# A change to a kernel

A Trainium2 kernel in raw Bass. Each change is traced through the code before it is run; then its result is given, and at the end why.

## The inputs

From the reference program:

~~~python
kernel_name = 'mk_adaln_d1_jaxref_r4_345ef3'
~~~

The reference program's inputs, by name, type and shape:

~~~text
L0_attn_x: float32 [16, 512, 256]
L0_attn_w_qkv: float32 [256, 768]
L0_attn_w_proj: float32 [256, 256]
L0_attn_b_proj: float32 [256]
L0_ffn_router_weight: float32 [16, 256]
L0_ffn_router_bias: float32 [16]
L0_ffn_w_gate: float32 [16, 128, 256]
L0_ffn_w_up: float32 [16, 128, 256]
L0_ffn_w_down: float32 [16, 256, 128]
L0_c: float32 [16, 256]
L0_wmod: float32 [256, 1536]
~~~

## The kernel

This version passes the check below. Parts that the changes do not touch are left out, as marked.

~~~python
from contextlib import ExitStack
import numpy as np
import concourse.bass as bass
from concourse import mybir
ALU = mybir.AluOpType
ACT = mybir.ActivationFunctionType
F32 = mybir.dt.float32
F32R = mybir.dt.float32r
BF16 = mybir.dt.bfloat16
AX_X = mybir.AxisListType.X
P = 128
BATCH, SEQ, DIM = 16, 512, 256
HEADS, HD = 16, 16
EXPERTS, INNER = 16, 128
GROUPS, TOP_GROUPS, TOP_K = 4, 2, 4
ROUTED_SCALE = 2.5
EPS = 1e-5
TILES = SEQ // P
KC = DIM // P
PAIRS = HEADS // 2
STRIP = 64
MROW = 48
OG = 4
SCALE = HD ** -0.5
NEG = -1e9
S_FILLS = 7
# ... lines 27 to 39 stand in the diff
    def at(self, b, k):
        return b * self.per + k
def wait(eng, signal, b, k):
    value = signal.at(b, k)
    if isinstance(value, int) and value <= 0:
        return
    eng.wait_ge(signal.sem, value)
def wait_apart(eng, signal, b, k, passed):
    wait(eng, signal, b, k)
    eng.sem_inc(passed.sem, 1)
def build(nc, x, wqkv, wproj, bproj, rw, rbias, wex, ct, wmod, cosq, sinq, tril_bias, ident, pick, out):
    with ExitStack() as ctx:
        def sb(name, shape, dt=F32):
            return ctx.enter_context(nc.sbuf_tensor(name, shape, dt))
# ... lines 54 to 60 left out
        w_part = [sb(n, [P, EXPERTS, EXPERT_W], F32R) for n in ("w_high", "w_low")]
# ... lines 62 to 64 left out
        idn = sb("idn", [P, P])
# ... lines 66 to 72 left out
        x_in = sb("x_in", [P, TILES, DIM])
        x1 = sb("x1", [P, TILES, DIM])
        x1_prev = sb("x1_prev", [P, TILES, DIM])
        h2_part = [sb(n, [P, KC, SEQ], F32R) for n in ("h2_high", "h2_low")]
# ... lines 77 to 80 left out
        OT = sb("OT", [P, HEADS // OG, SEQ])
# ... lines 82 to 88 left out
        cT = sb("cT", [2 * EXPERTS, SEQ], F32R)
# ... lines 90 to 92 left out
        mv = sb("mv", [P, TILES, 2])
        vare = sb("vare", [P, TILES])
# ... lines 95 to 101 stand in the diff
        QS, KS = stacks[:, 0], stacks[:, 1]
        flat = probs[:, :, :].rearrange("p a n -> p (a n)")
        h1T = flat[:, 0:KC * SEQ].rearrange("p (c n) -> p c n", c=KC)
        onT = flat[:, KC * SEQ:2 * KC * SEQ].rearrange("p (c n) -> p c n", c=KC)
        h2T = onT
        R = flat[:, 0:KC * SEQ].rearrange("p (i n) -> p i n", i=16)
        w_mod = [flat[:, 0:6 * DIM], OT[:, :, :].rearrange("p g n -> p (g n)")[:, 0:6 * DIM]]
        c_sb, c_e, c_d, c_r, c_s = (flat[:, 6 * DIM + i * 32:6 * DIM + i * 32 + 32] for i in range(5))
        gfin = flat[0:BATCH, 6 * DIM + 160:9 * DIM + 160].rearrange("p (t n) -> p t n", t=3)
        g16, sg16 = work[0:BATCH, 0, :], work[0:BATCH, 1, :]
        b16 = o_tok[0:BATCH, 0, :]
        stage = [t[:, :, :].rearrange("p t d -> p (t d)")[:, 0:EXPERT_W] for t in (x1, x1_prev)]
        ps_s = ps("ps_s", [P, 2, SEQ])
        ps_t = ps("ps_t", [P, 2, SEQ])
        ps_o = ps("ps_o", [P, SEQ])
# ... lines 117 to 119 left out
        gate_dram = nc.dram_tensor("gate_dram", (BATCH, 3, DIM), F32).ap()
# ... lines 121 to 123 left out
        expert_in = [signal(f"expert_in{i}", 0) for i in range(2)]
        w_high_done = signal("w_high_done", 0)
        w_low_done = signal("w_low_done", 0)
        setup_v = signal("setup_v", 0)
# ... lines 128 to 131 left out
        gates_out = signal("gates_out", 0)
# ... lines 133 to 153 left out
        exp_done = signal("exp_done", HEADS * T_FILLS)
# ... lines 155 to 158 left out
        h2_high = signal("h2_high", KC)
        h2_low = signal("h2_low", KC)
# ... lines 161 to 164 left out
        stack_ready = signal("stack_ready", 4 * TILES)
# ... lines 166 to 173 left out
        ln2 = signal("ln2", 4)
# ... lines 175 to 177 left out
        o_tok_ready = signal("o_tok_ready", TILES)
# ... lines 179 to 188 left out
        rstd2 = signal("rstd2", 1)
        out_ready = signal("out_ready", 2)
        ve_passed = signal("ve_passed", 0)
        po_passed = signal("po_passed", 0)
        LAST = BATCH - 1
        def every_batch(eng, first, middle, last):
            first(0)
            with eng.Fori(1, LAST) as b:
                middle(b)
# ... lines 198 to 204 stand in the diff
            def dram_x(b):
                return x[b].rearrange("(t p) d -> p t d", p=P)
            def gate_rows(b, lo, hi):
                src = gate_dram[b, lo:hi, :]
                return bass.AP(src.tensor, src.offset, [[0, P], [DIM, hi - lo], [1, DIM]]) if isinstance(b, int) \
                    else gate_dram[bass.ds(b, 1), lo:hi, :].broadcast_to([P, hi - lo, DIM])
            sp.dma_start(x_in[:], dram_x(0)).then_inc(x_loaded.sem, 16)
            sp.dma_start(c_sb, ct).then_inc(mod_in.sem, 16)
            for c in range(KC):
                sp.dma_start(w_mod[c], wmod[:, c, :]).then_inc(mod_in.sem, 16)
            sp.dma_start(b16, bproj.broadcast_to([BATCH, DIM])).then_inc(mod_in.sem, 16)
            sp.dma_start(idn[:], ident).then_inc(consts_in.sem, 16)
            sp.dma_start(cos_t[:], cosq).then_inc(consts_in.sem, 16)
            sp.dma_start(sin_t[:], sinq).then_inc(consts_in.sem, 16)
            sp.dma_start(mask[:], tril_bias).then_inc(consts_in.sem, 16)
            sp.dma_start(pick_f[:], pick).then_inc(consts_in.sem, 16)
            sp.dma_start(rb[:], rbias.broadcast_to([P, EXPERTS])).then_inc(consts_in.sem, 16)
# ... lines 222 to 236 stand in the diff
                wait(sp, stored, b - 1, 32)
                sp.dma_start(x1_prev[:], x1[:]).then_inc(prev_copied.sem, 16)
                wait(sp, y_ready, b - 1, 2)
                sp.dma_start(gate_b[:], gate_rows(b, 1, 2).rearrange("p o d -> p (o d)")).then_inc(gateb_loaded.sem, 16)
            def store(b):
                dst = out[b].rearrange("(t p) d -> p t d", p=P)
                for f in range(2):
                    wait(sp, out_ready, b, f + 1)
                    sp.dma_start(dst[:, 2 * f:2 * f + 2, :], x1_prev[:, 2 * f:2 * f + 2, :]).then_inc(stored.sem, 16)
            def batch(b, moe, more):
                if more:
                    wait(sp, h1_tr, b, KC)
                    wait(sp, h2_tr, b - 1, KC)
                    sp.dma_start(x_in[:], dram_x(b + 1)).then_inc(x_loaded.sem, 16)
# ... lines 251 to 256 stand in the diff
                sp.dma_start(gates[:, 1, :], gate_rows(b, 2, 3).rearrange("p o d -> p (o d)")).then_inc(gates_loaded.sem, 16)
                if moe:
                    store(b - 1)
            every_batch(sp, lambda b: batch(b, False, True), lambda b: batch(b, True, True),
# ... lines 261 to 263 left out
            sp.wait_ge(stored.sem, 32 * BATCH)
        @block.tensor
        def _(pe):
            mm = nc.tensor.matmul
            def fill_s(b, p, k):
# ... lines 269 to 346 left out
            def unit(b, u):
                gate(b, u)
                up(b, u)
                if u:
                    down(b, u - 1)
            def attention(b, moe):
                m = b - 1
                for p in range(PAIRS):
# ... lines 355 to 387 left out
                    if moe:
                        down(m, u[1] - 1)
# ... lines 390 to 398 stand in the diff
                for c in range(KC):
                    bank = ps_s[:, c, :]
                    for t in range(TILES):
                        ins = nc.tensor.transpose(bank[:, t * P:(t + 1) * P], x_in[:, t, c * P:(c + 1) * P], idn[:])
                    ins.then_inc(h1_tr.sem, 1)
            def qkv(b, t):
                if t == 0:
                    wait(pe, h1_ready, b, KC)
                wait(pe, roped, b, t)
                wait(pe, v_ready, b, t)
                hT = [h1T[:, c, t * P:(t + 1) * P] for c in range(KC)]
                for c in range(KC):
                    mm(ps_s[:, 0, :], hT[c], w_qkv[:, c, 0:2 * DIM], start=c == 0, stop=c == KC - 1)
                at = (t % 2) * DIM
# ... lines 413 to 424 stand in the diff
                    bank, src = ps_t[:, f % 2, :], (QS, KS)[k // 2]
                    for j in range(4):
                        p = 4 * (k % 2) + j
                        ins = nc.tensor.transpose(
                            bank[:, j * P:(j + 1) * P], src[:, 2 * p:2 * p + 2, :].rearrange("p h r -> p (h r)"), idn[:])
                    ins.then_inc(stack_tr.sem, 1)
# ... lines 431 to 443 stand in the diff
                    for c in range(KC):
                        at = (t % 2) * DIM + c * P
                        ins = nc.tensor.transpose(ps_o[:, at:at + P], o_tok[:, t, c * P:(c + 1) * P], idn[:])
                    if t % 2:
                        ins.then_inc(on_tr.sem, 1)
            def project(b, f):
                wait(pe, on_ready, b, f + 1)
                for t in (2 * f, 2 * f + 1):
                    for c in range(KC):
                        ins = mm(ps_o[:, (t % 2) * DIM:(t % 2 + 1) * DIM], onT[:, c, t * P:(t + 1) * P],
                                 w_proj[:, c, :], start=c == 0, stop=c == KC - 1)
                ins.then_inc(proj_done.sem, 1)
            def h2_transposes(b, c):
                if c == 0:
                    wait(pe, ln2, b, 4)
                wait(pe, h2_ready, b, c)
                for t in range(TILES):
                    ins = nc.tensor.transpose(ps_o[:, t * P:(t + 1) * P], x_in[:, t, c * P:(c + 1) * P], idn[:])
                ins.then_inc(h2_tr.sem, 1)
            def logits(b):
                wait(pe, h2_ready, b, KC)
                for t in range(TILES):
                    for c in range(KC):
                        ins = mm(ps_o[:, t * EXPERTS:(t + 1) * EXPERTS], h2T[:, c, t * P:(t + 1) * P],
                                 w_router[:, c, :], start=c == 0, stop=c == KC - 1)
                ins.then_inc(logits_done.sem, 1)
            def weight_transposes(b):
                wait(pe, router, b, ROUTER_STEPS)
                for t in range(TILES):
                    ins = nc.tensor.transpose(ps_o[0:2 * EXPERTS, t * P:(t + 1) * P], cs[:, t, :], idn[:])
                ins.then_inc(c_tr.sem, 1)
            def tail(b, moe, more):
                n, m = b + 1, b - 1
                def tail_unit(u):
                    if moe:
                        unit(m, UNITS - IN_TAIL + u)
                if more:
                    wait(pe, s_used, b, PAIRS * S_FILLS)
# ... lines 482 to 536 stand in the diff
            for i, (a, col) in enumerate([(1, 0), (1, 1), (0, 0), (0, 1), (4, 0), (4, 1), (3, 0), (3, 1)]):
                for c in range(KC):
# ... lines 539 to 542 left out
            for i, a in enumerate((2, 5)):
                for c in range(KC):
                    ins = mm(ps_o[0:BATCH, i * DIM:(i + 1) * DIM], scT[:, c, :], w_mod[c][:, a * DIM:(a + 1) * DIM],
                             start=c == 0, stop=c == KC - 1)
            ins.then_inc(setup_t.sem, 1)
            pe.wait_ge(consts_in.sem, 96)
            pe.wait_ge(weights_in.sem, 48)
# ... lines 550 to 556 stand in the diff
            pe.wait_ge(setup_v.sem, 11)
            def batch(b, moe, more):
# ... lines 559 to 566 left out
        def _(ac):
            def copy(dst, src):
                return nc.scalar.activation(dst, src, ACT.Copy)
            def exps(b, h, k):
                f = h * T_FILLS + k
# ... lines 572 to 577 stand in the diff
            def high(b, u):
                wait(ac, a_ready, b, u + 1)
                if u >= 2:
                    wait(ac, d_done, b, u - 1)
                else:
                    wait(ac, d_done, b - 1, UNITS)
                copy(a_part[0][:, u % 2, :], act[:, u % 2, :]).then_inc(a_high_done.sem, 1)
            def tanh(b, u):
                wait(ac, g_done, b, u + 1)
                if u >= 2:
                    wait(ac, a_low_done, b, u - 1)
                else:
                    wait(ac, a_low_done, b - 1, UNITS)
                nc.scalar.activation(act[:, u % 2, :], ps_g[:, 0:HALF], ACT.Tanh, scale=0.5).then_inc(tanh_done.sem, 1)
            def unit(b, u):
                if u:
                    high(b, u - 1)
                tanh(b, u)
            def o_out(b, g):
# ... lines 597 to 602 stand in the diff
                    u = after_pair(p)
# ... lines 604 to 609 stand in the diff
                        o_out(b, (2 * p - 1) // OG)
# ... lines 611 to 621 stand in the diff
                wait(ac, pv_done, b - 1, HEADS)
                for c in range(KC):
                    wait(ac, h1_tr, b, c + 1)
                    nc.scalar.activation(h1T[:, c, :], ps_s[:, c, :], ACT.Identity,
                                         scale=modA[:, c:c + 1], bias=modA[:, 2 + c:3 + c]).then_inc(h1_ready.sem, 1)
            def v_out(b, t):
                wait(ac, qkv_done, b, t + 1)
                wait(ac, pv_done, b - 1, HEADS)
                copy(V[:, t, :, 0:HD], ps_s[:, 1, (t % 2) * DIM:(t % 2 + 1) * DIM].rearrange("p (h d) -> p h d", d=HD))\
                    .then_inc(v_ready.sem, 1)
            def round_qk(b, t):
                wait(ac, rope_sum, b, t + 1)
                wait(ac, stack_tr, b, 4 * t)
                if t == 0:
                    wait(ac, o_tr, b - 1, TILES)
                src = work[:, 0, :].rearrange("p (s h d) -> p s h d", s=2, d=HD)
                for i, (dst, step) in enumerate(((QS, 2), (KS, 1))):
# ... lines 639 to 646 stand in the diff
                        wait(ac, t_filled, b - 1, HEADS * T_FILLS)
                    dst = (QT, KT)[k // 2][:, 4 * (k % 2):4 * (k % 2) + 4, t * P:(t + 1) * P]
                    copy(dst, ps_t[:, f % 2, :].rearrange("p (j n) -> p j n", j=4)).then_inc(stack_ready.sem, 1)
            def on_out(b, f):
                wait(ac, on_tr, b, f + 1)
                src = ps_o[:].rearrange("p (t c n) -> p c t n", t=2, c=KC)
                dst = onT[:, :, 2 * f * P:(2 * f + 2) * P].rearrange("p c (t n) -> p c t n", t=2)
                copy(dst, src).then_inc(on_ready.sem, 1)
            def h2_out(b, c):
                if c == 0:
                    wait(ac, mod_b, b, 1)
                    wait(ac, proj_done, b, 2)
                wait(ac, h2_tr, b, c + 1)
                nc.scalar.activation(h2T[:, c, :], ps_o[:], ACT.Identity,
                                     scale=modB[:, c:c + 1], bias=modB[:, 2 + c:3 + c]).then_inc(h2_ready.sem, 1)
# ... lines 662 to 666 left out
            def tail(b, moe, more):
                n, m = b + 1, b - 1
                def tail_high(u):
                    if moe:
                        high(m, UNITS - IN_TAIL + u)
                def tail_tanh(u):
                    if moe:
                        tanh(m, UNITS - IN_TAIL + u)
# ... lines 675 to 677 left out
                tail_tanh(0)
                tail_high(0)
                tail_tanh(1)
                if more:
                    v_out(n, 0)
# ... lines 683 to 736 stand in the diff
                copy(cT[:], ps_o[0:2 * EXPERTS, :]).then_inc(ct_ready.sem, 1)
            ac.wait_ge(mod_in.sem, 64)
            nc.scalar.activation(c_e, c_sb, ACT.Exp, scale=-1.0).then_inc(setup_a.sem, 1)
            ac.wait_ge(setup_p.sem, 5)
            ac.wait_ge(gates_out.sem, 16)
            h1_out(0)
# ... lines 743 to 752 stand in the diff
            every_batch(ac, lambda b: batch(b, False, True), lambda b: batch(b, True, True),
                        lambda b: batch(b, True, False))
            for u in range(UNITS):
                unit(LAST, u)
            high(LAST, UNITS - 1)
        @block.vector
        def _(ve):
            tt, ts, stt = nc.vector.tensor_tensor, nc.vector.tensor_scalar, nc.vector.scalar_tensor_tensor
            def row_max(b, p, k):
                f = p * S_FILLS + k
                wait_apart(ve, s_filled, b, f + 1, ve_passed)
                h = 2 * p + k // 3
                for qt, at in (((3, 0),), ((2, 0),), ((0, 0), (1, 2 * P)))[k % 3]:
                    n = (qt + 1) * P
                    ins = nc.vector.tensor_tensor_reduce(
                        out=ps_s[:, f % 2, at:at + n], in0=ps_s[:, f % 2, at:at + n], in1=mask[:, SEQ - n:SEQ], scale=1.0,
                        scalar=-3.0e38, op0=ALU.add, op1=ALU.max, accum_out=mmax[:, h, qt:qt + 1])
                ins.then_inc(s_used.sem, 1)
            def maxima(b, p):
                wait(ve, s_used, b, p * S_FILLS + 6)
                wait(ve, s_filled, b, p * S_FILLS)
                src = mmax[:, 2 * p:2 * p + 2, :]
                dst = mt[:, :, :].rearrange("p t (h r) -> p h t r", h=2)
                high, low = dst[:, :, :, MROW:MROW + 1], dst[:, :, :, MROW + 1:MROW + 2]
                src = src.unsqueeze(3)
# ... lines 778 to 802 left out
            def unit(b, u):
                gate_tanh(b, u)
                weigh(b, u)
                gate_up(b, u)
# ... lines 807 to 815 left out
            def norm(b, src, dst, sig, rs, first):
                if first:
# ... lines 818 to 825 left out
                    ts(vare[:], mv[:, :, 1], EPS, None, ALU.add).then_inc(sig.sem, 1)
                else:
                    wait(ve, rs, b, 1)
                    for t in range(TILES):
                        ins = ts(dst[:, t, :], src[:, t, :], mv[:, t, 0:1], rstd[:, t:t + 1], ALU.subtract, ALU.mult)
                    ins.then_inc(sig.sem, 1)
            def norm1(b, first):
                if first:
# ... lines 834 to 839 stand in the diff
                    if p + 1 < PAIRS:
                        for k in ks:
                            row_max(b, p + 1, k)
                for p in range(PAIRS):
                    u = after_pair(p)
# ... lines 845 to 850 stand in the diff
                    reds(4)
# ... lines 852 to 856 left out
                    if moe:
# ... lines 858 to 868 stand in the diff
                        norm1(b + 1, False)
# ... lines 870 to 875 left out
            def first_scores(b, k0):
                for k in range(k0, S_FILLS - 1):
                    row_max(b, 0, k)
                maxima(b, 0)
                maxima_in(b, 0)
# ... lines 881 to 883 left out
                return mods[:, bass.ds(b, 1), lo:lo + 4].rearrange("p o n -> p (o n)")
# ... lines 885 to 891 stand in the diff
                   lin[:, t % 2, :].unsqueeze(2).broadcast_to([P, HEADS, HD]), ALU.mult).then_inc(o_tok_ready.sem, 1)
            def rope(b, t):
                wait(ve, qkv_done, b, t + 1)
                wait(ve, low_ready, b, t)
                wait(ve, rounded, b, 2 * t)
                wait(ve, rope_sum, b, t)
                src = ps_s[:, 0, :].rearrange("p (h s d) -> p h s d", s=2, d=HD // 2)
                c = work[:, 1, :].rearrange("p (h s d) -> p h s d", s=2, d=HD // 2)
                full = [P, 2 * HEADS, 2, HD // 2]
                tt(work[:, 0, :].rearrange("p (g d) -> p g d", d=HD // 2),
                   ps_s[:, 0, :].rearrange("p (g d) -> p g d", d=HD // 2),
                   cos_t[:, t:t + 1, :].broadcast_to([P, 4 * HEADS, HD // 2]), ALU.mult)
                tt(c, src[:, :, ::-1, :], sin_t[:, t:t + 1, :, :].broadcast_to(full), ALU.mult).then_inc(roped.sem, 1)
            def low_qk(b, t):
                wait(ve, rounded, b, 2 * t + 2)
                src = work[:, 0, :].rearrange("p (s h d) -> p s h d", s=2, d=HD)
                tt(QS[:, :, HD:2 * HD].bitcast(F32R), src[:, 0], QS[:, :, 0:HD], ALU.subtract)
                tt(KS[:, :, 2 * HD:3 * HD].bitcast(F32R), src[:, 1], KS[:, :, 0:HD], ALU.subtract)\
                    .then_inc(low_ready.sem, 1)
            def residual(b, f):
# ... lines 912 to 916 left out
                tt(view, view, gates[:, 1:2, :].broadcast_to([P, 2, DIM]), ALU.add).then_inc(xg_add.sem, 1)
# ... lines 918 to 920 left out
                tt(t1, ps_o[:].rearrange("p (t d) -> p t d", t=2), gates[:, 0:1, :].broadcast_to([P, 2, DIM]),
                   ALU.mult).then_inc(ga_mul.sem, 1)
# ... lines 923 to 932 stand in the diff
                    k[0] += 1
                    ins.then_inc(router.sem, 1)
                    then(ve, router, b, k[0])
                G = GROUPS
                r = [R[:, i, :] for i in range(16)]
                te = lambda i: R[:, i, :].rearrange("p (t e) -> p t e", t=TILES)
# ... lines 939 to 956 left out
                elif part == 1:
# ... lines 958 to 971 left out
                    ts(pen, chosen, -1.0, -NEG, ALU.add, ALU.mult)
                    step(tt(r[4].rearrange("p (x o) -> p x o", o=G), r[3].rearrange("p (x o) -> p x o", o=G), four4(chosen), ALU.mult))
                    step(tt(r[5].rearrange("p (x o) -> p x o", o=G), r[4].rearrange("p (x o) -> p x o", o=G), four4(pen), ALU.add), lambda *a: wait_apart(*a, ve_passed))
                    for t in range(TILES):
# ... lines 976 to 999 stand in the diff
            def tail(b, moe, more):
                n, m = b + 1, b - 1
                def units(*us):
                    if moe:
                        for u in us:
# ... lines 1005 to 1058 stand in the diff
            ve.wait_ge(setup_v.sem, 1)
            nc.vector.reciprocal(c_r, c_d).then_inc(setup_v.sem, 1)
            ve.wait_ge(setup_v.sem, 2)
            tt(c_s, c_r, c_sb, ALU.mult).then_inc(setup_v.sem, 1)
            ve.wait_ge(setup_t.sem, 1)
            src = ps_u[:, 0:8 * BATCH].rearrange("p (i b) -> p b i", i=8)
# ... lines 1065 to 1070 left out
            ts(g16, g16, -1.0, None, ALU.add).then_inc(setup_v.sem, 1)
            ts(sg16, ps_o[0:BATCH, :], -1.0, None, ALU.mult).then_inc(setup_v.sem, 1)
            ve.wait_ge(setup_v.sem, 7)
            stt(out=sg16, in0=sg16, scalar=0.25, in1=ps_o[0:BATCH, :], op0=ALU.max, op1=ALU.max).then_inc(setup_v.sem, 1)
            ve.wait_ge(setup_v.sem, 8)
            tt(gfin[:, 0:2, :].rearrange("p t n -> p (t n)"), g16, sg16, ALU.mult).then_inc(setup_v.sem, 1)
            ve.wait_ge(setup_v.sem, 9)
            tt(gfin[:, 2, :], gfin[:, 0, :], b16, ALU.mult).then_inc(setup_v.sem, 1)
# ... lines 1079 to 1085 stand in the diff
            norm1(0, False)
            nc.vector.tensor_copy(modA[:], mods[:, 0, 0:4]).then_inc(mod_a.sem, 1)
            for t in range(TILES):
# ... lines 1089 to 1098 stand in the diff
            every_batch(ve, lambda b: batch(b, False, True), lambda b: batch(b, True, True),
                        lambda b: batch(b, True, False))
            for u in range(UNITS):
                unit(LAST, u)
            scaled(LAST, 1)
        @block.gpsimd
        def _(po):
# ... lines 1106 to 1120 left out
            def low(b, u):
                wait(po, a_high_done, b, u + 1)
                po.tensor_tensor(a_part[1][:, u % 2, :], act[:, u % 2, :], a_part[0][:, u % 2, :].bitcast(F32),
                                 ALU.subtract).then_inc(a_low_done.sem, 1)
                if u == EXPERTS:
                    add_stream(b, 0)
            def add_stream(b, f):
                if f == 0:
                    wait(po, prev_copied, b, 16)
# ... lines 1130 to 1135 stand in the diff
                po.memset(KS[:, :, MROW:MROW + 2], 1.0).then_inc(consts_set.sem, 1)
                po.memset(KS[:, :, MROW + 2:STRIP], 0.0).then_inc(consts_set.sem, 1)
            def attention(b, moe, more):
                m = b - 1
                for p in range(PAIRS):
                    u = after_pair(p)
                    if moe and u[0]:
                        low(m, u[0] - 1)
                    mask_probs(b, 2 * p)
# ... lines 1145 to 1153 stand in the diff
                n, m = b + 1, b - 1
                def lows(*us):
                    if moe:
                        for u in us:
                            low(m, UNITS - IN_TAIL + u)
# ... lines 1159 to 1178 stand in the diff
            po.memset(mt[:], 0.0).then_inc(setup_p.sem, 1)
            po.memset(half[:], -0.5).then_inc(setup_p.sem, 1)
            po.memset(before[:], 1.0).then_inc(setup_p.sem, 1)
            po.wait_ge(setup_p.sem, 4)
# ... lines 1183 to 1238 left out
~~~

## The check

Each version is built for the chip and then run in the instruction-level simulator with its race detector on. The run must end, and the outputs must be finite and agree with the reference within bounds. A version can fail by a data race, a semaphore race, a deadlock, NaN or inf, wrong values, a read of memory that it has not written, or a refusal by the build. The simulator fills memory that was never written with NaN and refuses most reads of bytes that still belong to an earlier tile.

## Change 1, to the kernel above

~~~diff
--- before.py
+++ after.py
@@ -27,13 +27,13 @@
 T_FILLS = 3
 KT_AT = {0: 0, 1: SEQ, 3: SEQ + 3 * P, 2: 2 * SEQ}
 PROBS = 2 * SEQ + 2 * P
-ROUTER_AT = (0, 7, 15, 23, 33)
+ROUTER_AT = (0, 7, 15, 20, 25)
 ROUTER_STEPS = ROUTER_AT[-1]
 EXPERT_W = 2 * KC * INNER + DIM
 PRODUCTS = ((0, 0), (0, 1), (1, 0))
 HALF = SEQ // 2
 UNITS = 2 * EXPERTS
-IN_TAIL = 14
+IN_TAIL = 16
 class Signal:
     def __init__(self, sem, per):
         self.sem, self.per = sem, per
@@ -95,7 +95,7 @@
         rstd = sb("rstd", [P, TILES])
         lin = sb("lin", [P, 2, HEADS])
         before = sb("before", [P, TILES * GROUPS * GROUPS])
-        pfx = sb("pfx", [P, 2, TILES, 8 + EXPERTS])
+        top4 = sb("top4", [P, TILES, 8])
         m8 = sb("m8", [P, TILES, 8])
         cs = sb("cs", [P, TILES, 2 * EXPERTS])
         stacks = OT[:, :, :].rearrange("p g n -> p (g n)").rearrange("p (s h r) -> p s h r", s=2, r=STRIP)
@@ -198,7 +198,7 @@
             last(LAST)
         block = ctx.enter_context(nc.Block())
         def after_pair(p):
-            return list(range(9 * p // 4, 9 * (p + 1) // 4))
+            return [2 * p, 2 * p + 1]
         assert [u for p in range(PAIRS) for u in after_pair(p)] == list(range(UNITS - IN_TAIL))
         @block.sync
         def _(sp):
@@ -222,15 +222,15 @@
             sp.dma_start(w_qkv[:], wqkv).then_inc(weights_in.sem, 16)
             sp.dma_start(w_proj[:], wproj).then_inc(weights_in.sem, 16)
             sp.dma_start(w_router[:], rw).then_inc(weights_in.sem, 16)
-            for e in range(EXPERTS):
-                if e >= 2:
-                    sp.wait_ge(w_low_done.sem, e - 1)
-                sp.dma_start(stage[e % 2], wex[:, e, :]).then_inc(expert_in[e % 2].sem, 16)
-                if e == 1:
-                    sp.wait_ge(setup_v.sem, 10)
-                    sp.dma_start(gate_dram, gfin).then_inc(gates_out.sem, 16)
-            sp.wait_ge(gates_out.sem, 16)
-            sp.wait_ge(w_low_done.sem, EXPERTS)
+            sp.wait_ge(setup_v.sem, 10)
+            sp.dma_start(gate_dram, gfin).then_inc(gates_out.sem, 16)
+            def experts_weights():
+                for e in range(EXPERTS):
+                    if e >= 2:
+                        sp.wait_ge(w_low_done.sem, e - 1)
+                    sp.dma_start(stage[e % 2], wex[:, e, :]).then_inc(expert_in[e % 2].sem, 16)
+                sp.wait_ge(gates_out.sem, 16)
+                sp.wait_ge(w_low_done.sem, EXPERTS)
             def set_aside(b):
                 wait(sp, x1_ready, b, 2)
                 wait(sp, ln2, b, 4)
@@ -251,6 +251,8 @@
                 if moe:
                     set_aside(b - 1)
                     wait(sp, prev_copied, b - 1, 16)
+                else:
+                    experts_weights()
                 sp.dma_start(x1[:], dram_x(b)).then_inc(xres_loaded.sem, 16)
                 wait(sp, x1_ready, b - 1, 2)
                 sp.dma_start(gates[:, 0, :], gate_rows(b, 0, 1).rearrange("p o d -> p (o d)")).then_inc(gates_loaded.sem, 16)
@@ -390,9 +392,6 @@
                     if more:
                         fill_s(b, p + 1, 6)
                     values(b, h0)
-                    if moe:
-                        for v in u[2:]:
-                            unit(m, v)
                 values(b, HEADS - 1)
             def h1_transposes(b):
                 wait(pe, ln1, b, 4)
@@ -413,12 +412,13 @@
                 for c in range(KC):
                     ins = mm(ps_s[:, 1, at:at + DIM], hT[c], w_qkv[:, c, 2 * DIM:3 * DIM], start=c == 0, stop=c == KC - 1)
                 ins.then_inc(qkv_done.sem, 1)
-            def stack(b, t):
+            def stack(b, t, half_):
                 wait(pe, rounded, b, 2 * t + 2)
                 wait(pe, low_ready, b, t + 1)
                 if t == 0:
                     wait(pe, consts_set, b, 3)
-                for k in range(4):
+                    wait(pe, o_tok_ready, b - 1, TILES)
+                for k in (2 * half_, 2 * half_ + 1):
                     f = 4 * t + k
                     if f >= 2:
                         wait(pe, stack_ready, b, f - 1)
@@ -431,13 +431,14 @@
             def o_transposes(b, t):
                 if t == 0:
                     wait(pe, ot_ready, b, HEADS // OG)
-                if t:
-                    wait(pe, o_tok_ready, b, t)
+                    wait(pe, exp_done, b, HEADS * T_FILLS)
+                if t >= 2:
+                    wait(pe, o_tok_ready, b, t - 1)
                 for g in range(HEADS // OG):
-                    ins = nc.tensor.transpose(ps_o[:, g * P:(g + 1) * P], OT[:, g, t * P:(t + 1) * P], idn[:])
+                    ins = nc.tensor.transpose(ps_t[:, t % 2, g * P:(g + 1) * P], OT[:, g, t * P:(t + 1) * P], idn[:])
                 ins.then_inc(o_tr.sem, 1)
             def on_transposes(b, f):
-                wait(pe, o_tok_ready, b, TILES)
+                wait(pe, o_tok_ready, b, 2 * f + 2)
                 if f:
                     wait(pe, ga_mul, b, 1)
                 for t in (2 * f, 2 * f + 1):
@@ -482,55 +483,69 @@
                     h1_transposes(n)
                 tail_unit(0)
                 o_transposes(b, 0)
+                o_transposes(b, 1)
                 if more:
                     qkv(n, 0)
                 tail_unit(1)
-                o_transposes(b, 1)
+                o_transposes(b, 2)
+                o_transposes(b, 3)
                 tail_unit(2)
-                o_transposes(b, 2)
-                tail_unit(3)
-                o_transposes(b, 3)
                 if more:
                     qkv(n, 1)
                 on_transposes(b, 0)
+                tail_unit(3)
+                project(b, 0)
+                if more:
+                    stack(n, 0, 0)
                 tail_unit(4)
-                project(b, 0)
-                if more:
-                    wait(pe, exp_done, b, HEADS * T_FILLS)
-                    stack(n, 0)
+                if more:
+                    stack(n, 0, 1)
+                on_transposes(b, 1)
                 tail_unit(5)
-                on_transposes(b, 1)
+                project(b, 1)
+                if more:
+                    qkv(n, 2)
                 tail_unit(6)
-                project(b, 1)
-                if more:
-                    qkv(n, 2)
+                if more:
+                    stack(n, 1, 0)
                 tail_unit(7)
                 if more:
-                    stack(n, 1)
+                    stack(n, 1, 1)
+                    qkv(n, 3)
                 tail_unit(8)
+                h2_transposes(b, 0)
+                if more:
+                    stack(n, 2, 0)
                 tail_unit(9)
-                h2_transposes(b, 0)
-                if more:
-                    qkv(n, 3)
+                if more:
+                    stack(n, 2, 1)
+                h2_transposes(b, 1)
+                logits(b)
                 tail_unit(10)
-                h2_transposes(b, 1)
-                if more:
-                    stack(n, 2)
+                if more:
+                    stack(n, 3, 0)
                 tail_unit(11)
-                logits(b)
+                if more:
+                    stack(n, 3, 1)
                 tail_unit(12)
                 tail_unit(13)
+                tail_unit(14)
+                if more:
+                    wait(pe, stack_ready, n, 4 * TILES)
+                    fill_s(n, 0, 0)
+                    fill_s(n, 0, 1)
+                tail_unit(15)
+                if more:
+                    fill_s(n, 0, 2)
+                    fill_s(n, 0, 3)
+                weight_transposes(b)
+                if more:
+                    fill_s(n, 0, 4)
                 if moe:
                     down(m, UNITS - 1)
                 if more:
-                    stack(n, 3)
-                    wait(pe, stack_ready, n, 4 * TILES)
-                    for k in range(5):
-                        fill_s(n, 0, k)
-                weight_transposes(b)
-                if more:
-                    for k in range(5, S_FILLS):
-                        fill_s(n, 0, k)
+                    fill_s(n, 0, 5)
+                    fill_s(n, 0, 6)
             pe.wait_ge(mod_in.sem, 64)
             pe.wait_ge(setup_v.sem, 3)
             scT = c_s.rearrange("p (c b) -> p c b", c=KC)
@@ -550,7 +565,8 @@
             h1_transposes(0)
             for t in range(TILES):
                 qkv(0, t)
-                stack(0, t)
+                stack(0, t, 0)
+                stack(0, t, 1)
             wait(pe, stack_ready, 0, 4 * TILES)
             for k in range(S_FILLS):
                 fill_s(0, 0, k)
@@ -572,6 +588,8 @@
                 wait(ac, t_filled, b, f + 1)
                 if k == 0:
                     wait(ac, pv_done, b, h - 1)
+                if f == 0:
+                    wait(ac, h2_low, b - 1, KC)
                 at, n = ((0, SEQ), (SEQ, SEQ), (2 * SEQ, 2 * P))[k]
                 nc.scalar.activation(probs[:, h % 2, at:at + n], ps_t[:, f % 2, 0:n], ACT.Exp, scale=SCALE)\
                     .then_inc(exp_done.sem, 1)
@@ -597,6 +615,9 @@
                 wait(ac, pv_done, b, OG * (g + 1))
                 wait(ac, stack_tr, b, 4 * TILES)
                 copy(OT[:, g, :], ps_o[:]).then_inc(ot_ready.sem, 1)
+            def split_weights(e):
+                ac.wait_ge(expert_in[e % 2].sem, 16 * (e // 2 + 1))
+                copy(w_part[0][:, e, :], stage[e % 2]).then_inc(w_high_done.sem, 1)
             def attention(b, moe):
                 m = b - 1
                 for p in range(PAIRS):
@@ -604,6 +625,8 @@
                     exps(b, 2 * p, 0)
                     if moe:
                         unit(m, u[0])
+                    else:
+                        split_weights(u[0])
                     exps(b, 2 * p, 1)
                     exps(b, 2 * p, 2)
                     if p and (2 * p - 1) % OG == OG - 1:
@@ -611,11 +634,10 @@
                     exps(b, 2 * p + 1, 0)
                     if moe:
                         unit(m, u[1])
+                    else:
+                        split_weights(u[1])
                     exps(b, 2 * p + 1, 1)
                     exps(b, 2 * p + 1, 2)
-                    if moe:
-                        for v in u[2:]:
-                            unit(m, v)
                 o_out(b, HEADS // OG - 1)
             def h1_out(b):
                 wait(ac, mod_a, b, 1)
@@ -639,8 +661,8 @@
                     view = dst[:, :, 0:MROW].rearrange("p h (s d) -> p s h d", d=HD)[:, 0:step + 1:step]
                     nc.scalar.activation(view.bitcast(F32R), src[:, i:i + 1].broadcast_to([P, 2, HEADS, HD]), ACT.Copy)\
                         .then_inc(rounded.sem, 1)
-            def stack_out(b, t):
-                for k in range(4):
+            def stack_out(b, t, half_):
+                for k in (2 * half_, 2 * half_ + 1):
                     f = 4 * t + k
                     wait(ac, stack_tr, b, f + 1)
                     if t == 0 and k == 0:
@@ -683,54 +705,62 @@
                 tail_high(1)
                 tail_tanh(2)
                 tail_high(2)
+                on_out(b, 0)
                 tail_tanh(3)
+                if more:
+                    v_out(n, 1)
+                    round_qk(n, 0)
                 tail_high(3)
-                on_out(b, 0)
+                if more:
+                    stack_out(n, 0, 0)
                 tail_tanh(4)
                 if more:
-                    round_qk(n, 0)
+                    stack_out(n, 0, 1)
                 tail_high(4)
-                if more:
-                    v_out(n, 1)
-                    stack_out(n, 0)
+                on_out(b, 1)
                 tail_tanh(5)
+                if more:
+                    round_qk(n, 1)
                 tail_high(5)
-                on_out(b, 1)
                 tail_tanh(6)
                 if more:
-                    round_qk(n, 1)
+                    v_out(n, 2)
                 tail_high(6)
+                if more:
+                    stack_out(n, 1, 0)
                 tail_tanh(7)
+                if more:
+                    stack_out(n, 1, 1)
                 tail_high(7)
-                if more:
-                    v_out(n, 2)
-                    stack_out(n, 1)
                 tail_tanh(8)
+                if more:
+                    v_out(n, 3)
+                    round_qk(n, 2)
                 tail_high(8)
+                h2_out(b, 0)
+                if more:
+                    stack_out(n, 2, 0)
                 tail_tanh(9)
                 if more:
-                    round_qk(n, 2)
+                    stack_out(n, 2, 1)
+                h2_out(b, 1)
                 tail_high(9)
-                h2_out(b, 0)
-                tail_tanh(10)
-                tail_high(10)
-                h2_out(b, 1)
-                if more:
-                    v_out(n, 3)
-                    stack_out(n, 2)
-                tail_tanh(11)
-                tail_high(11)
                 wait(ac, logits_done, b, 1)
                 nc.scalar.activation(R[:, 15, :], ps_o[:, 0:TILES * EXPERTS], ACT.Exp, scale=-1.0)\
                     .then_inc(rexp_done.sem, 1)
-                tail_tanh(12)
+                tail_tanh(10)
                 if more:
                     round_qk(n, 3)
-                tail_high(12)
-                tail_tanh(13)
-                tail_high(13)
-                if more:
-                    stack_out(n, 3)
+                tail_high(10)
+                if more:
+                    stack_out(n, 3, 0)
+                tail_tanh(11)
+                if more:
+                    stack_out(n, 3, 1)
+                for u in range(12, IN_TAIL):
+                    tail_high(u - 1)
+                    tail_tanh(u)
+                tail_high(IN_TAIL - 1)
                 h2_round(b)
                 wait(ac, c_tr, b, 1)
                 wait(ac, g_done, b - 1, UNITS)
@@ -743,10 +773,8 @@
             for t in range(TILES):
                 v_out(0, t)
                 round_qk(0, t)
-                stack_out(0, t)
-            for e in range(EXPERTS):
-                ac.wait_ge(expert_in[e % 2].sem, 16 * (e // 2 + 1))
-                copy(w_part[0][:, e, :], stage[e % 2]).then_inc(w_high_done.sem, 1)
+                stack_out(0, t, 0)
+                stack_out(0, t, 1)
             def batch(b, moe, more):
                 attention(b, moe)
                 tail(b, moe, more)
@@ -834,6 +862,10 @@
                     wait(ve, x_loaded, b, 16)
                     wait(ve, rstd2, b - 2, 1)
                 norm(b, x_in, x_in, ln1, rstd1, first)
+            def split_weights(e):
+                ve.wait_ge(w_high_done.sem, e + 1)
+                tt(w_part[1][:, e, :], stage[e % 2], w_part[0][:, e, :].bitcast(F32), ALU.subtract)\
+                    .then_inc(w_low_done.sem, 1)
             def attention(b, moe, more):
                 m = b - 1
                 def reds(*ks):
@@ -845,6 +877,8 @@
                     reds(0, 1)
                     if moe:
                         gate_tanh(m, u[0])
+                    else:
+                        split_weights(u[0])
                     reds(2, 3)
                     if moe:
                         weigh(m, u[0])
@@ -858,11 +892,10 @@
                         gate_tanh(m, u[1])
                         weigh(m, u[1])
                         gate_up(m, u[1])
+                    else:
+                        split_weights(u[1])
                     if p + 1 < PAIRS:
                         maxima_in(b, p + 1)
-                    if moe:
-                        for v in u[2:]:
-                            unit(m, v)
                     if more and p == 2:
                         norm1(b + 1, True)
                     if more and p == 4:
@@ -885,7 +918,7 @@
             def o_token(b, t):
                 wait(ve, o_tr, b, t + 1)
                 wait(ve, on_tr, b - 1, 2)
-                src = ps_o[:].rearrange("p (h r) -> p h r", r=32)
+                src = ps_t[:, t % 2, :].rearrange("p (h r) -> p h r", r=32)
                 nc.vector.reciprocal(lin[:, t % 2, :].unsqueeze(2), src[:, :, HD:HD + 1]).then_inc(linv.sem, 1)
                 wait(ve, linv, b, t + 1)
                 tt(o_tok[:, t, :].rearrange("p (h d) -> p h d", d=HD), src[:, :, 0:HD],
@@ -923,10 +956,6 @@
                 wait(ve, ga_mul, b, f + 1)
                 wait(ve, xg_add, b, f + 1)
                 tt(view, view, t1, ALU.add).then_inc(x1_ready.sem, 1)
-            def h2_rest(b, c):
-                wait(ve, h2_high, b, c + 1)
-                tt(h2_part[1][:, c, :], h2T[:, c, :], h2_part[0][:, c, :].bitcast(F32), ALU.subtract)\
-                    .then_inc(h2_low.sem, 1)
             def route(b, part):
                 k = [ROUTER_AT[part]]
                 def step(ins, then=wait):
@@ -976,24 +1005,19 @@
                         ins = nc.vector.max(m8[:, t, :], r[5][:, t * EXPERTS:(t + 1) * EXPERTS])
                     step(ins)
                 elif part == 2:
-                    th = m8[:, :, TOP_K - 1:TOP_K].broadcast_to([P, TILES, EXPERTS])
-                    body = lambda i: pfx[:, i, :, 8:8 + EXPERTS]
-                    tt(te(6), te(5), th, ALU.is_gt)
-                    step(tt(body(0), te(5), th, ALU.is_equal))
-                    step(nc.vector.reduce_sum(r[13][:, 0:TILES].unsqueeze(2), te(6), AX_X))
-                    step(nc.vector.tensor_copy(te(8), body(0)))
-                    for i, s in enumerate((1, 2, 4, 8)):
-                        step(tt(body((i + 1) % 2), body(i % 2), pfx[:, i % 2, :, 8 - s:8 - s + EXPERTS], ALU.add))
-                    step(tt(te(9), body(0), r[13][:, 0:TILES].unsqueeze(2).broadcast_to([P, TILES, EXPERTS]), ALU.add))
-                else:
-                    step(stt(out=r[10], in0=r[9], scalar=float(TOP_K), in1=r[8], op0=ALU.is_le, op1=ALU.mult))
-                    step(tt(r[11], r[10], r[6], ALU.add))
+                    step(nc.vector.tensor_copy(top4[:, :, 0:TOP_K], m8[:, :, 0:TOP_K]),
+                         lambda *a: wait_apart(*a, ve_passed))
+                    for t in range(TILES):
+                        ins = nc.vector.match_replace(r[6][:, t * EXPERTS:(t + 1) * EXPERTS], top4[:, t, :],
+                                                      r[5][:, t * EXPERTS:(t + 1) * EXPERTS], NEG)
+                    step(ins)
+                    step(tt(r[11], r[6], r[5], ALU.not_equal))
                     step(tt(r[14], r[11], r[2], ALU.mult))
                     step(nc.vector.reduce_sum(r[13][:, 4:8].unsqueeze(2), te(14), AX_X))
-                    step(ts(r[13][:, 8:12], r[13][:, 4:8], 1e-20, None, ALU.add))
+                else:
+                    step(ts(r[13][:, 8:12], r[13][:, 4:8], 1e-20, 2 / ROUTED_SCALE, ALU.add, ALU.mult))
                     step(nc.vector.reciprocal(r[13][:, 12:16], r[13][:, 8:12]))
-                    step(ts(r[13][:, 16:20], r[13][:, 12:16], ROUTED_SCALE / 2, None, ALU.mult))
-                    step(tt(te(15), te(14), r[13][:, 16:20].unsqueeze(2).broadcast_to([P, TILES, EXPERTS]), ALU.mult))
+                    step(tt(te(15), te(14), r[13][:, 12:16].unsqueeze(2).broadcast_to([P, TILES, EXPERTS]), ALU.mult))
                     step(nc.vector.tensor_copy(cs[:, :, 0:EXPERTS].bitcast(F32R), te(15)))
                     step(tt(cs[:, :, EXPERTS:2 * EXPERTS].bitcast(F32R), te(15), cs[:, :, 0:EXPERTS], ALU.subtract))
                 assert k[0] == ROUTER_AT[part + 1], k[0]
@@ -1005,54 +1029,51 @@
                             unit(m, UNITS - IN_TAIL + u)
                 units(0)
                 o_token(b, 0)
+                o_token(b, 1)
                 units(1)
-                o_token(b, 1)
+                o_token(b, 2)
+                o_token(b, 3)
                 if more:
                     rope(n, 0)
-                units(2)
-                o_token(b, 2)
-                units(3)
-                o_token(b, 3)
-                units(4)
+                units(2, 3)
                 if more:
                     low_qk(n, 0)
                     rope(n, 1)
                 residual(b, 0)
-                units(5, 6)
+                units(4, 5)
                 if more:
                     low_qk(n, 1)
                 residual(b, 1)
                 wait(ve, x1_ready, b, 2)
+                units(6)
+                norm(b, x1, x_in, ln2, rstd2, True)
+                if more:
+                    rope(n, 2)
                 units(7)
-                norm(b, x1, x_in, ln2, rstd2, True)
-                if more:
-                    rope(n, 2)
+                norm(b, x1, x_in, ln2, rstd2, False)
                 units(8)
-                norm(b, x1, x_in, ln2, rstd2, False)
-                units(9)
                 if more:
                     low_qk(n, 2)
-                units(10)
-                if more:
                     rope(n, 3)
+                units(9, 10)
+                if more:
+                    low_qk(n, 3)
+                route(b, 0)
                 units(11)
-                route(b, 0)
+                route(b, 1)
                 units(12)
-                if more:
-                    low_qk(n, 3)
-                route(b, 1)
+                route(b, 2)
                 units(13)
-                route(b, 2)
-                if more:
-                    for k in range(3):
-                        row_max(n, 0, k)
-                h2_rest(b, 0)
-                h2_rest(b, 1)
+                route(b, 3)
+                units(14)
+                if more:
+                    row_max(n, 0, 0)
+                    row_max(n, 0, 1)
+                units(15)
+                if more:
+                    first_scores(n, 2)
                 if moe:
                     scaled(m, 1)
-                route(b, 3)
-                if more:
-                    first_scores(n, 3)
             nc.vector.memset(ps_o[:], 0.0).then_inc(o_cleared.sem, 1)
             ve.wait_ge(setup_a.sem, 1)
             ts(c_d, c_e, 1.0, None, ALU.add).then_inc(setup_v.sem, 1)
@@ -1079,7 +1100,7 @@
             ve.wait_ge(consts_in.sem, 96)
             ve.wait_ge(setup_v.sem, 10)
             nc.vector.tensor_copy(pick_r[:], pick_f[:]).then_inc(setup_v.sem, 1)
-            nc.vector.memset(pfx[:], 0.0).then_inc(setup_v.sem, 1)
+            nc.vector.memset(top4[:], NEG).then_inc(setup_v.sem, 1)
             ve.wait_ge(setup_v.sem, 12)
             ve.wait_ge(setup_p.sem, 5)
             norm1(0, True)
@@ -1089,10 +1110,6 @@
                 rope(0, t)
                 low_qk(0, t)
             first_scores(0, 0)
-            for e in range(EXPERTS):
-                ve.wait_ge(w_high_done.sem, e + 1)
-                tt(w_part[1][:, e, :], stage[e % 2], w_part[0][:, e, :].bitcast(F32), ALU.subtract)\
-                    .then_inc(w_low_done.sem, 1)
             def batch(b, moe, more):
                 attention(b, moe, more)
                 tail(b, moe, more)
@@ -1130,6 +1147,10 @@
                 wait(po, y_ready, b, f + 1)
                 x_ = x1_prev[:, 2 * f:2 * f + 2, :].rearrange("p t d -> p (t d)")
                 po.tensor_tensor(x_, x_, y_sb[:], ALU.add).then_inc(out_ready.sem, 1)
+            def h2_rest(b, c):
+                wait(po, h2_high, b, c + 1)
+                po.tensor_tensor(h2_part[1][:, c, :], h2T[:, c, :], h2_part[0][:, c, :].bitcast(F32), ALU.subtract)\
+                    .then_inc(h2_low.sem, 1)
             def stack_constants(b):
                 wait_apart(po, o_tr, b - 1, TILES, po_passed)
                 po.memset(QS[:, :, MROW:STRIP], 0.0).then_inc(consts_set.sem, 1)
@@ -1145,9 +1166,6 @@
                     if moe:
                         low(m, u[1] - 1)
                     mask_probs(b, 2 * p + 1)
-                    if moe:
-                        for v in u[2:]:
-                            low(m, v - 1)
                     if more and p == 3:
                         inv_std(b + 1, ln1, rstd1)
             def tail(b, moe, more):
@@ -1159,20 +1177,22 @@
                 lows(-1, 0, 1)
                 if more:
                     rope_add(n, 0)
-                lows(2, 3)
+                lows(2)
                 if more:
                     stack_constants(n)
-                lows(4)
+                lows(3)
                 if more:
                     rope_add(n, 1)
-                lows(5, 6, 7)
+                lows(4, 5, 6)
                 inv_std(b, ln2, rstd2)
                 if more:
                     rope_add(n, 2)
-                lows(8, 9, 10)
+                lows(7, 8)
                 if more:
                     rope_add(n, 3)
-                lows(11, 12, 13)
+                lows(*range(9, IN_TAIL))
+                h2_rest(b, 0)
+                h2_rest(b, 1)
                 if moe:
                     add_stream(m, 1)
             po.memset(V[:, :, :, HD:HD + 1], 1.0).then_inc(setup_p.sem, 1)
~~~

### Trace

1. The diff in order:
 - Constants: `ROUTER_AT` ends at 25, `IN_TAIL` is 16, and `top4` [P,4,8] replaces `pfx`.
 - `after_pair` becomes two units per pair.
 - SP: the gate store comes alone, and the expert loads move into batch 0 as `experts_weights()`.
 - PE: `stack` is split in halves, `o_transposes` goes to `ps_t[:, t % 2]`, and the tail is reordered.
 - ACT: `exps` gains an `h2_low` wait, `split_weights` sits in attention, and the tail is reordered.
 - VE: `split_weights` in attention, `o_token` reads `ps_t`, router parts 2 and 3 are rewritten, `h2_rest` is removed.
 - Pool: gains `h2_rest`, and the order of the lows changes.

2. Unit counts. `UNITS` = 32. Pairs 0..7 give units 0..15, and the tail gives `UNITS - IN_TAIL + u` = 16..31, so the assert holds. Pool's lows run: p=0 skips -1 and does 0; p=7 does 13 and 14; the tail starts at `lows(-1, 0, 1)` = 15, 16, 17 and then covers 2, 3, 4-6, 7-8 and 9-15, ending at 31. No unit is missed or repeated. VE's `units` calls are 0; 1; 2,3; 4,5; 6; 7; 8; 9,10; 11..15, which is complete. ACT has a high and a tanh for each of 0..15.

3. Expert weights. Do stage buffers get overwritten early? Stage e+2 waits `w_low_done` ≥ e+1, which VE raises after its subtraction for e, itself behind `w_high_done` ≥ e+1. Both readers are therefore finished. Expert e waits `16 * (e // 2 + 1)` on its parity's semaphore, with one DMA in flight per semaphore. The `x1` load follows `sp.wait_ge(w_low_done.sem, EXPERTS)`. The gate rows are read only after `gates_out` 16.

4. Can batch 0 lock? SP sends `x_in` for batch 1 before the experts, after `h1_tr`, which setup supplies. ACT's split sits where the unit's tanh stood, and VE's where `gate_tanh` stood; split(e) needs the stage, hence VE's split(e-2), always earlier on VE. Setup no longer waits for experts: `gates_out` needs only `setup_v` 10, and no step leading there needs a later SP line. The weights' first readers are batch-1 units, after PE has passed tail waits such as `ln2` that VE raises after its splits, and after ACT's exps that follow its copies.

5. `ps_t` reuse. `o_transposes(b, 0)` waits `exp_done` 48, so every ACT read of both banks is over. Tile 2 reuses bank 0 behind `o_tok_ready` ≥ 1, tile 3 reuses bank 1 behind ≥ 2. `stack(n, 0, 0)` waits `o_tok_ready(b, 4)` before f=0. From f=2 on, `stack_ready` ≥ f-1 frees the bank. Four 128-column transposes fill all 512 columns, so `o_token` reads only written words. PSUM is legal for VE, with one PSUM tensor input in its `tt`.

6. `ps_o`. The block that kept `o_out` reads ahead of reuse is `ot_ready`, still waited in `o_transposes(b, 0)` before `on_transposes`. `on_transposes(b, 0)` waits two tokens and reads exactly tiles 0 and 1; f=1 waits four and `ga_mul` 1, so VE has read the first projection. `project` waits `on_ready`; `h2_transposes` waits `ln2` 4, later on VE than residual 1.

7. Router. Part 2 has copy, match_replace, not_equal, product, sum: 15 to 20. Part 3 has scale, reciprocal, product, copy, subtraction: 20 to 25. The `top4` tail is `NEG`; unchosen entries of r[5] are 0 plus (0-1)·1e9 = `NEG` exactly, since 1e9 is exact in fp32. Matching `NEG` rewrites `NEG`, so `not_equal` marks only the four picks, duplicates included one by one. The factor 0.8 before the reciprocal gives 1.25/(sum), the old scale. The copy into `top4` and its read are separated by the step wait; VE's DRAIN alone would not make that safe, per the Trainium skill's VectorE page, and the wait is there.

8. Aliases in `probs`. `R` covers `h1T`. ACT writes R[15] after `v_out(n, 3)`, which waits `qkv_done` 4, so all reads of `h1T` are over. `h2T` is now read late by Pool: could the next exps overwrite it? `wait(ac, h2_low, b - 1, KC)` at f=0 closes this. VE's R reads end with router 25, behind `c_tr`, which ACT waits for.

9. `h2_part[1]` is written by Pool: are old units still reading it? Pool has done low(31), behind ACT's high(31), behind VE's gate product, behind PE's gate and up of unit 31. All readers are done. Operands are SBUF on Pool, which is legal.

10. Tail order, walked for a cycle at a middle batch.
 - `qkv(n,1)` needs rope 0, which VE issues before unit 2, and v 0, after tanh 1: available.
 - `stack(n,0,0)` needs round 0 (after ACT tanh 3), low 0 (VE after unit 3) and the constants (Pool after low 2): all precede it, and PE has issued unit 3.
 - ACT `stack_out(n,0,0)` precedes tanh 4, but PE's stack precedes unit 4: consistent.
 - `on_transposes(b,1)` follows unit 4 and needs residual 0, before VE's unit 4: fine.
 - rope 2 needs `qkv(n,2)`, before PE unit 6. The second `norm` needs Pool's `inv_std`, after low 6, whose high 6 precedes ACT's `stack_out(n,1,0)`.
 - `qkv(n,3)` needs rope 2 (VE before unit 7) and v 2: available. low 2 follows VE unit 8; `stack(n,2,0)` is after PE unit 8.
 - `h2_out` 0 and 1 straddle tanh 9, with PE's `stack(n,2,1)`, `h2_transposes(b,1)` and `logits` in the same order.
 - low 3 follows VE unit 10, with round 3 between tanh 10 and high 10; `stack(n,3,0)` follows PE unit 10.
 - Router 25 is reached before VE unit 14; `fill_s` 2 and 3 follow PE unit 15 and need row maxima 0 and 1, before VE unit 15.

 No backward edge appears.

11. Unseen: the bodies of `fill_s`, `gate`, `h2_round` and the `t1` alias in `residual`. No finding is drawn from them.

12. Nothing found breaks an order or a value. The riskiest new access is Pool's late read of `h2T` under the next batch's `probs`, closed by `wait(ac, h2_low, b - 1, KC)`; next is `ps_t` between `o_token` and `stack`, closed by `wait(pe, o_tok_ready, b - 1, TILES)`. The forecast is a pass, with the unseen bodies as the remaining doubt.

Verdict before the run: it passes the check (chance of passing: 79 in 100).

### Result

The version passed the check.

## Why change 1 passed

A near version produced NaN or inf:

~~~text
NonfiniteError: lin has 15360 nonfinite elements, 46.875%
~~~

From that version to this one:

~~~diff
--- before.py
+++ after.py
@@ -919,5 +919,5 @@
                 wait(ve, o_tr, b, t + 1)
                 wait(ve, on_tr, b - 1, 2)
-                src = ps_o[:].rearrange("p (h r) -> p h r", r=32)
+                src = ps_t[:, t % 2, :].rearrange("p (h r) -> p h r", r=32)
                 nc.vector.reciprocal(lin[:, t % 2, :].unsqueeze(2), src[:, :, HD:HD + 1]).then_inc(linv.sem, 1)
                 wait(ve, linv, b, t + 1)
~~~

The easiest place to break was the move of the output transposes to `ps_t[:, t % 2, ...]`: writer and reader must change together, and `o_tr` orders them in time without naming a bank. The line that keeps it right is `src = ps_t[:, t % 2, :].rearrange("p (h r) -> p h r", r=32)` in `o_token`. This rule comes from the code.

The near version kept `ps_o[:]` there. `ps_o` still held the untransposed output that `o_out` copies into `OT`, so every partition's columns HD, HD+32, … went to `reciprocal`, whose output is `lin`, the tensor in the message.

Likely, each 32-row head strip carries 16 value rows and one sum row (`V` has a ones column at HD), and the other 15 rows keep the zeros of `nc.vector.memset(ps_o[:], 0.0)`. Their reciprocals are inf, and 15/32 is the message's 46.875%.

Its count is not taken over the tensor's own size: 15360 at that share means 32768 elements, while `lin` has 128 · 2 · 16 = 4096. The `tt` after `reciprocal` reads `lin[:, t % 2, :]` broadcast to `[P, HEADS, HD]`, which is 128 · 16 · 16 = 32768.

Bank reuse is kept by `wait(pe, o_tok_ready, b, t - 1)`, `wait(pe, exp_done, b, HEADS * T_FILLS)` and `wait(pe, o_tok_ready, b - 1, TILES)`.

On a chip. No chip run of this version is shown, and a pass in the simulator leaves that open.

The trace in hindsight. The forecast was right. Step 5 decided it: it matched the `ps_t` transposes with `o_token`'s read, the point where the near version fails, and gave the reuse waits. Recounted: 48 exps, units 0 to 31, router 15, 20, 25, and 1/0.8 = 1.25 hold. 

Step 9 and the reader claims of step 4 rest partly on left-out bodies (`gate`, `up`, `gate_up`). The passing run settles, for the checker only, step 11's doubt about `fill_s`, `h2_round` and `t1`, and step 10's ordering.

To carry over. When an intermediate result moves to another PSUM tensor, check that every consumer names the new tensor and the same slot as the producer: a semaphore orders the read but does not redirect it. Then check the new bank's earlier and later users.
